# A change to a kernel

A Trainium2 kernel in Tile for eight cores. Each change is traced through the code before it is run; then its result is given, and at the end why.

## The inputs

From the reference program:

~~~python
kernel_name = 'mk_adj_resnorm_d2_adj_r2_da5f37'
~~~

The reference program's inputs, by name, type and shape, before any split over the cores:

~~~text
x: bfloat16 [6144, 128]
adj: bfloat16 [6144, 6144]
L0_gnn_u: bfloat16 [6144, 2]
L0_gnn_W1: bfloat16 [128, 128]
L0_gnn_b1: bfloat16 [128]
L0_gnn_W2: bfloat16 [128, 128]
L0_gnn_b2: bfloat16 [128]
L0_gnn_Wg: bfloat16 [256, 128]
L0_gnn_bg: bfloat16 [128]
L0_gnn_Wn: bfloat16 [128, 2]
L0_gnn_bn: bfloat16 [2]
L0_gnn_g_in: bfloat16 [128]
L0_gnn_b_in: bfloat16 [128]
L0_gnn_g_out: bfloat16 [128]
L0_gnn_b_out: bfloat16 [128]
L1_gnn_weight: bfloat16 [128, 128]
L1_gnn_bias: bfloat16 [128]
~~~

## The kernel

This version passes the check below. Lines that stand in the diff are not repeated here, as marked.

~~~python
import concourse.bass as bass
from concourse import mybir
from concourse.masks import make_identity
from concourse.kernels.custom_comms.mesh import tile_mesh_allgather_device
F32 = mybir.dt.float32
BF = mybir.dt.bfloat16
ALU = mybir.AluOpType
ACT = mybir.ActivationFunctionType
N, D, P, NCORE = 6144, 128, 128, 8
NB = N // P
# ... lines 11 to 17 stand in the diff
MAXN = 1.0 - 0.004
ZCLIP = 1.0 - 2.0 ** -23
ATMAX2 = 2.0 * 1.1334330
TINY = 1e-15
TINY2 = 1e-18
def input_shard_spec():
    rows = ("core_a", "core_b", "hbm")
    return {"adj": (rows, None), "x": (rows, None), "L0_gnn_u": (rows, None)}
def kernel(tc, ins, outs):
    nc = tc.nc
    v, s, g = nc.vector, nc.scalar, nc.gpsimd
    out = outs[0]
    x, adj = ins["x"], ins["adj"]
    def ts(o, i, s1, op0, s2=None, op1=None, eng=v):
        if op1 is None:
            eng.tensor_scalar(o, i, s1, None, op0)
        else:
# ... lines 35 to 44 stand in the diff
        def load(name, shape, ap, eng, dt=BF):
            t = cst.tile(shape, dt, name=name)
            eng.dma_start(out=t[:], in_=ap)
            return t
        col = lambda nm: ins[nm][:].rearrange("(p o) -> p o", o=1)
        row = lambda nm: ins[nm][:].partition_broadcast(P)
        SP = {mybir.EngineType.SP}
        order_sp = tc.manual_schedule(engines=SP)
        order_sp.__enter__()
        xo = load("xo", [P, NJ, D], x.rearrange("(j p) d -> p j d", p=P), nc.sync)
        wn = load("wn", [P, 2], ins["L0_gnn_Wn"][:, :], s)
        gin = load("gin", [P, 1], col("L0_gnn_g_in"), nc.sync)
        bin_ = load("bin", [P, 1], col("L0_gnn_b_in"), s)
        ub = load("ub", [P, NJ, 2], ins["L0_gnn_u"].rearrange("(j p) c -> p j c", p=P), nc.sync)
        bnb = load("bnb", [P, 2], row("L0_gnn_bn"), s)
        gB = load("gB", [P, D], row("L0_gnn_g_in"), nc.sync)
        bB = load("bB", [P, D], row("L0_gnn_b_in"), s)
        aT = [big.tile([P, NB, 2 * P], BF, name=f"aT{c}") for c in range(NJ // 2)]
        aTj = [aT[j // 2][:, :, (j % 2) * P:(j % 2 + 1) * P] for j in range(NJ)]
        anat = {}
        def load_plain(j, pieces):
            if j not in anat:
                anat[j] = nat.tile([P, N], BF, name="anat")
            for q in pieces:
# ... lines 69 to 74 stand in the diff
        wtop = cst.tile([P, 2, D], BF, name="wtop")
        wbot = cst.tile([P, 3, D], BF, name="wbot")
        brow = cst.tile([1, 3, D], BF, name="brow")
        g.dma_start(out=wtop[:, 0, :], in_=ins["L0_gnn_Wg"][0:D, :])
        g.dma_start(out=wtop[:, 1, :], in_=ins["L0_gnn_W1"][:, :])
        g.dma_start(out=wbot[:, 0, :], in_=ins["L0_gnn_Wg"][D:2 * D, :])
        g.dma_start(out=wbot[:, 2, :], in_=ins["L0_gnn_W2"][:, :])
        for i, nm in enumerate(("L0_gnn_bg", "L0_gnn_b1", "L0_gnn_b2")):
            g.dma_start(out=brow[:, i, :], in_=ins[nm][:].unsqueeze(0))
        epst = cst.tile([P, 1], F32, name="epst")
        v.memset(epst[:], LN_EPS)
        tint = cst.tile([P, 1], F32, name="tint")
        v.memset(tint[:], TINY2)
        ones = cst.tile([P, P], F32, name="ones")
        v.memset(ones[:], 1.0)
        onr = cst.tile([1, P], BF, name="onr")
        v.memset(onr[:], 1.0)
        def rstd_(o, var):
            s.activation(o, var, ACT.Ln, bias=epst[:])
            s.activation(o, o, ACT.Exp, scale=-0.5)
        def tanh_of_exp(o):
            ts(o, o, 1.0, ALU.add)
            v.reciprocal(o, o)
            ts(o, o, -2.0, ALU.mult, 1.0, ALU.add)
        wdw = cst.tile([P, 3], F32, name="wdw")
        v.tensor_tensor(wdw[:, 2:3], wn[:, 1:2], wn[:, 0:1], ALU.subtract)
        v.tensor_tensor(wdw[:, 0:1], wdw[:, 2:3], gin[:], ALU.mult)
        v.tensor_tensor(wdw[:, 1:2], wdw[:, 2:3], bin_[:], ALU.mult)
        w3t = cst.tile([P, 4], BF, name="w3t")
        rem = cst.tile([P, 2], F32, name="rem")
        v.tensor_copy(w3t[:, 0:1], wdw[:, 0:1])
        v.tensor_tensor(rem[:, 0:1], wdw[:, 0:1], w3t[:, 0:1], ALU.subtract)
        v.tensor_copy(w3t[:, 1:2], rem[:, 0:1])
        v.tensor_tensor(rem[:, 1:2], rem[:, 0:1], w3t[:, 1:2], ALU.subtract)
        v.tensor_copy(w3t[:, 2:3], rem[:, 1:2])
        uf = cst.tile([P, NJ, 2], F32, name="uf")
        ts(uf[:], ub[:], 1e-10, ALU.max, 1.0, ALU.min)
        s.activation(uf[:], uf[:], ACT.Ln)
        ts(uf[:], uf[:], 0.0, ALU.min, -1.0, ALU.mult)
        ts(uf[:], uf[:], 1e-10, ALU.add)
        s.activation(uf[:], uf[:], ACT.Ln)
        order_pe = tc.manual_schedule(engines={mybir.EngineType.PE})
        order_pe.__enter__()
        pxt = ps.tile([P, GRP, P], BF, name="pt", bufs=2)
        for j in range(NJ):
# ... lines 120 to 128 stand in the diff
                                 start=(t == 0 and j == 0), stop=(t == 2), skip_group_check=True)
        cc2 = cst.tile([P, 2], F32, name="cc2")
        bnd = cst.tile([P, 1], F32, name="bnd")
        v.tensor_tensor(bnd[:], bnb[:, 0:1], bnb[:, 1:2], ALU.subtract)
        ts(cc2[:], pc[:, 0:2], -1.0, ALU.mult)
        ngd = cst.tile([P, NJ], F32, name="ngd")
        v.tensor_tensor(ngd[:], uf[:, :, 1], uf[:, :, 0], ALU.subtract)
        ts(ngd[:], ngd[:], cc2[:, 1:2], ALU.add, bnd[:], ALU.add)
        st = cst.tile([P, NJ, 6], F32, name="st")
        mv0 = cst.tile([P, NJ, 2], F32, name="mv0")
        for j in range(NJ):
            v.bn_stats(st[:, j, :], xo[:, j, :])
        for j in range(NJ):
            v.bn_aggr(mv0[:, j, :], st[:, j, :])
        rr = cst.tile([P, NJ], F32, name="rr")
        t1 = cst.tile([P, NJ], F32, name="t1")
        gate = cst.tile([P, NJ], F32, name="gate")
        nmr = cst.tile([P, NJ], F32, name="nmr")
        rstd_(rr[:], mv0[:, :, 1])
        v.scalar_tensor_tensor(t1[:], mv0[:, :, 0], cc2[:, 0:1], pdot[:, 0:NJ], ALU.mult, ALU.add)
        v.scalar_tensor_tensor(nmr[:], mv0[:, :, 0], -1.0, rr[:], ALU.mult, ALU.mult)
        v.tensor_tensor(t1[:], t1[:], rr[:], ALU.mult)
        v.tensor_tensor(gate[:], t1[:], ngd[:], ALU.is_gt)
        xn = cst.tile([P, NJ, D], BF, name="xn")
        xg = cst.tile([P, NJ, D], BF, name="xg")
        gx = cst.tile([P, NJ, D], BF, name="gx")
        H = NJ // 2
        fl = lambda t: t[:].rearrange("p a d -> p (a d)")
        xga = [big.tile([P, NCORE, H, D], BF, name=f"xga{h}") for h in range(2)]
        bc = lambda t: t[:].unsqueeze(1).to_broadcast([P, H, D])
        block = tc.collective(replica_groups=GROUPS, shared_outs=[xga[0][:], xga[1][:]], sems=2)
        cc = block.__enter__()
        def gather(cc, sem, o, i):
            inc = cc.remote_dma_broadcast_einops(o, i, remote_sem=sem, repeat="R p f -> S p R f")
            cc.wait_inc(sem, inc, acquire=[o])
        for h in range(2):
            hs = slice(h * H, (h + 1) * H)
            for j in range(h * H, (h + 1) * H):
                if j % H == 2:
                    s.activation(xn[:, j, :], xo[:, j, :], ACT.Identity, scale=rr[:, j:j + 1], bias=nmr[:, j:j + 1])
                else:
                    ts(xn[:, j, :], xo[:, j, :], mv0[:, j, 0:1], ALU.subtract, rr[:, j:j + 1], ALU.mult)
            v.tensor_tensor(xn[:, hs, :], xn[:, hs, :], bc(gB), ALU.mult)
            v.tensor_tensor(xn[:, hs, :], xn[:, hs, :], bc(bB), ALU.add)
            for j in range(h * H, (h + 1) * H):
                if j % H == 2:
                    s.activation(xg[:, j, :], xn[:, j, :], ACT.Copy, scale=gate[:, j:j + 1])
                else:
                    ts(xg[:, j, :], xn[:, j, :], gate[:, j:j + 1], ALU.mult)
# ... lines 178 to 188 stand in the diff
        hbias = load("hbias", [P, D], row("L1_gnn_bias"), nc.sync)
# ... lines 190 to 196 stand in the diff
        ncopy = [0]
        def ptrans(j, qs=range(NB // GRP), on=None):
            for q in qs:
                pt = ps.tile([P, GRP, P], BF, name="pt", bufs=2)
                for k in range(GRP):
                    b = q * GRP + k
                    nc.tensor.transpose(pt[:, k, :], anat[j][:, b * P:(b + 1) * P], idb[:])
                o = aTj[j][:, q * GRP:(q + 1) * GRP, :]
                if on is s or (on is None and ncopy[0] % 5 in (1, 3)):
                    s.copy(o, pt[:])
                else:
                    v.tensor_copy(o, pt[:])
                ncopy[0] += 1
        v.tensor_copy(gx[:], gate[:].unsqueeze(2).to_broadcast([P, NJ, D]))
        v1T = cst.tile([P, NJ, P], BF, name="v1T")
        gT = cst.tile([P, NJ, P], BF, name="gT")
        def own_transposes():
            for src, dst in ((xn, v1T), (gx, gT)):
                pt = ps.tile([P, GRP, P], BF, name="pt", bufs=2)
# ... lines 216 to 229 stand in the diff
        v.tensor_tensor(brow[:, 1, :], brow[:, 1, :], brow[:, 2, :], ALU.subtract)
        junk = cst.tile([P, D], F32, name="junk")
        hc = cst.tile([P, 8], F32, name="hc")
        s.activation(junk[:], hbias[:], ACT.Square, accum_out=hc[:, 0:1])
        s.activation(hc[:, 1:2], hc[:, 0:1], ACT.Ln, bias=tint[:])
        s.activation(hc[:, 2:3], hc[:, 1:2], ACT.Exp, scale=0.5)
        s.activation(hc[:, 3:4], hc[:, 1:2], ACT.Exp, scale=-0.5)
        ts(hc[:, 2:3], hc[:, 2:3], 40.0, ALU.min)
        s.activation(hc[:, 2:3], hc[:, 2:3], ACT.Exp, scale=2.0)
        tanh_of_exp(hc[:, 2:3])
        v.scalar_tensor_tensor(hc[:, 4:5], hc[:, 2:3], MAXN, hc[:, 3:4], ALU.min, ALU.mult)
        hb = cst.tile([P, D], F32, name="hb")
        ts(hb[:], hbias[:], hc[:, 4:5], ALU.mult)
        v.tensor_tensor(hc[:, 5:6], hc[:, 4:5], hc[:, 4:5], ALU.mult)
        v.tensor_tensor(hc[:, 5:6], hc[:, 5:6], hc[:, 0:1], ALU.mult)
        y2 = hc[:, 5:6]
        ts(hc[:, 6:7], y2, 1.0, ALU.add)
        y21 = hc[:, 6:7]
        hbc = cst.tile([P, 1], BF, name="hbc")
        ts(hbc[:], hbcol[:], hc[:, 4:5], ALU.mult)
        wx = cst.tile([P, 130], BF, name="wx")
        neg1 = cst.tile([P, P], BF, name="neg1")
        v.memset(neg1[:], -1.0)
        wsb = cst.tile([P, D + 1], F32, name="wsb")
        x1 = [cst.tile([P, 2, D], BF, name=f"x1_{c}") for c in range(NJ // 2)]
        xta = [big.tile([P, NCORE, D], BF, name=f"xta{j}") for j in range(NJ)]
        oa = [big.tile([P, NCORE, 2, D], BF, name=f"oa{c}") for c in range(NJ // 2)]
# ... lines 257 to 409 stand in the diff
                    pS[i] = pS[pr, "bank"][:, 0, :]
# ... lines 411 to 513 stand in the diff
~~~

## The check

Each version is built for the chip and then run in the instruction-level simulator with its race detector on. The run must end, and the outputs must be finite and agree with the reference within bounds. A version can fail by a data race, a semaphore race, a deadlock, NaN or inf, wrong values, a read of memory that it has not written, or a refusal by the build. The simulator fills memory that was never written with NaN and refuses most reads of bytes that still belong to an earlier tile. Tile gives a tile its slot at its first write; tiles of one tag take their slots in the order in which the code first writes them, while other ready work may be reordered; a deadlock over slots is found when the kernel is built.

## Change 1, to the kernel above

~~~diff
--- before.py
+++ after.py
@@ -11,7 +11,7 @@
 ROWS = N // NCORE
 NJ = ROWS // P
 GROUPS = [list(range(NCORE))]
-MODES = "PPPTTT"
+MODES = "PPTTTT"
 PIECE = 16
 GRP = 8
 LN_EPS = 1e-5
@@ -35,10 +35,10 @@
             eng.tensor_scalar(o, i, s1, s2, op0, op1)
     with (
         tc.sbuf_pool(name="big", bufs=1) as big,
-        tc.sbuf_pool(name="nat", bufs=4) as nat,
+        tc.sbuf_pool(name="nat", bufs=2) as nat,
         tc.sbuf_pool(name="cst", bufs=1) as cst,
-        tc.sbuf_pool(name="wk", bufs=2) as wk,
-        tc.sbuf_pool(name="sm", bufs=3) as sm,
+        tc.sbuf_pool(name="wk", bufs=3) as wk,
+        tc.sbuf_pool(name="sm", bufs=6) as sm,
         tc.psum_pool(name="ps", bufs=1) as ps,
     ):
         s.preload_act_table_set("natural_log_exp_and_others")
@@ -69,6 +69,7 @@
                 c0, c1 = q * PIECE * P, (q + 1) * PIECE * P
                 nc.sync.dma_start(out=anat[j][:, c0:c1], in_=adj[j * P:(j + 1) * P, c0:c1])
         load_plain(0, range(3))
+        load_plain(1, range(1))
         order_sp.__exit__(None, None, None)
         idb = cst.tile([P, P], BF, name="idb")
         make_identity(nc, idb[:])
@@ -120,9 +121,9 @@
             nc.tensor.transpose(pxt[:, j, :], xo[:, j, :], idb[:])
         xT = cst.tile([P, NJ, P], BF, name="xT")
         s.copy(xT[:], pxt[:, 0:NJ, :])
-        pc = ps.tile([P, 2, 512], F32, name="E3")[:, 0, :]
+        pc = ps.tile([P, 512], F32, name="E3a")[:]
         nc.tensor.matmul(pc[:, 0:2], ones[:], wdw[:, 0:2], start=True, stop=True)
-        pdot = ps.tile([P, 512], F32, name="mx")[:]
+        pdot = ps.tile([P, 512], F32, name="E3b")[:]
         for j in range(NJ):
             for t in range(3):
                 nc.tensor.matmul(pdot[:, j:j + 1], xT[:, j, :], w3t[:, t:t + 1],
@@ -178,11 +179,10 @@
             gather(cc, cc.sems[h], xga[h][:].rearrange("p r j d -> p r (j d)"),
                    xg[:, hs, :].rearrange("p j d -> p (j d)"))
         block.__exit__(None, None, None)
-        anat[1] = nat.tile([P, N], BF, name="anat")
-        v.tensor_copy(anat[1][:, 0:1], xg[:, NJ - 1, 0:1])
+        v.tensor_copy(anat[1][:, PIECE * P:PIECE * P + 1], xg[:, NJ - 1, 0:1])
         order_sp = tc.manual_schedule(engines=SP)
         order_sp.__enter__()
-        load_plain(1, range(3))
+        load_plain(1, [1, 2])
         w3 = load("w3", [P, D], ins["L1_gnn_weight"][:, :], nc.sync)
         goutb = load("goutb", [P, D], row("L0_gnn_g_out"), nc.sync)
         boutb = load("boutb", [P, D], row("L0_gnn_b_out"), nc.sync)
@@ -190,7 +190,8 @@
         hbcol = load("hbcol", [P, 1], col("L1_gnn_bias"), nc.sync)
         for j in range(2, NJ):
             if MODES[j] == "T":
-                nc.sync.dma_start_transpose(out=aTj[j], in_=adj[j * P:(j + 1) * P, :])
+                for b0, b1 in ([(0, NB // 2), (NB // 2, NB)] if j == NJ - 1 else [(0, NB)]):
+                    nc.sync.dma_start_transpose(out=aTj[j][:, b0:b1, :], in_=adj[j * P:(j + 1) * P, b0 * P:b1 * P])
             else:
                 load_plain(j, range(3))
         order_sp.__exit__(None, None, None)
@@ -216,14 +217,6 @@
                 for j in range(NJ):
                     nc.tensor.transpose(pt[:, j, :], src[:, j, :], idb[:])
                 s.copy(dst[:], pt[:, 0:NJ, :])
-            pw = ps.tile([P, GRP, P], BF, name="pt", bufs=2)
-            nc.tensor.transpose(pw[:, 0, :], w3[:], idb[:])
-            v.tensor_copy(wx[:, 0:D], pw[:, 0, :])
-            pv = ps.tile([P, 2, 512], F32, name="E3")[:, 0, :]
-            nc.tensor.matmul(pv[:, 0:1], w3[:], hbc[:], start=True, stop=True)
-            v.tensor_copy(wx[:, D:D + 1], pv[:, 0:1])
-            nc.tensor.matmul(pv[:, 2:D + 3], neg1[:], wx[:, 0:D + 1], start=True, stop=True, skip_group_check=True)
-            v.tensor_copy(wsb[:], pv[:, 2:D + 3])
         xbo = cst.tile([P, NJ, D], F32, name="xbo")
         v.tensor_tensor(xbo[:], xo[:], boutb[:].unsqueeze(1).to_broadcast([P, NJ, D]), ALU.add)
         ts(wbot[:, 1, :], wbot[:, 2, :], -1.0, ALU.mult)
@@ -257,153 +250,317 @@
         block = tc.collective(replica_groups=GROUPS, sems=2 * NJ,
                               shared_outs=[t[:] for t in xta] + [t[:] for t in oa])
         cc = block.__enter__()
-        def meanvar(t, r, n):
-            b6 = sm.tile([P, 2, 6], F32, name="b6")
-            mv = sm.tile([P, 2, 2], F32, name="mv")
-            for k in range(n):
-                v.bn_stats(b6[:, k, :], t[:, k, :])
-                v.bn_aggr(mv[:, k, :], b6[:, k, :])
-            rstd_(r, mv[:, 0:n, 1])
-            return mv
         KO = [(h, R, j) for h in range(2) for R in range(NCORE) for j in range(H)]
+        KR = [(h, R, j) for R in range(NCORE) for h in range(2) for j in range(H)]
         pVt = {}
         def aggregate(j, bs=range(NB)):
             if j not in pVt:
                 pair = ps.tile([P, 2, P], F32, name="V")
                 pVt[j], pVt[j + 1] = pair[:, 0, :], pair[:, 1, :]
             for b in bs:
-                h, R, jj = KO[b]
+                h, R, jj = KO[b] if j < 2 else KR[b]
                 nc.tensor.matmul(pVt[j], xga[h][:, R, jj, :], aTj[j][:, R * NJ + h * H + jj, :],
                                  start=(b == 0), stop=(b == NB - 1), skip_group_check=True)
-        def chain(tiles, alone=None):
+        def op(eng, cost, dep=True, after=0.0):
+            return ("op", eng, cost, dep, after)
+        oD = lambda cost, dep=True: op("D", cost, dep)
+        oA = lambda cost, dep=True: op("A", cost, dep)
+        oE = lambda cost, dep=True, after=0.0: op("E", cost, dep, after)
+        oG = lambda cost, dep=True: op("G", cost, dep)
+        LAT = {"D": 0.13, "A": 0.14, "E": 0.12, "G": 0.13}
+        MARK = {}
+        def merge(strands, t0):
+            free = dict.fromkeys(LAT, t0)
+            live = []
+            def spawn(gen, t, rank):
+                th = {"g": gen, "ready": t, "prev": t, "rank": rank, "next": None}
+                live.append(th)
+                step(th)
+            def step(th):
+                th["next"] = next(th["g"], ("end",))
+                settle(th)
+            def settle(th):
+                while True:
+                    nx = th["next"]
+                    if nx[0] == "wait":
+                        if nx[1] not in MARK:
+                            return
+                        th["ready"] = max(th["ready"], MARK[nx[1]])
+                        th["prev"] = th["ready"]
+                    elif nx[0] == "set":
+                        MARK[nx[1]] = th["ready"] + nx[2]
+                    elif nx[0] == "spawn":
+                        spawn(nx[1], th["ready"], th["rank"] + nx[2])
+                    else:
+                        return
+                    th["next"] = next(th["g"], ("end",))
+            for rank, gen in strands:
+                spawn(gen, t0, rank)
+            while live:
+                for th in live:
+                    settle(th)
+                live[:] = [th for th in live if th["next"][0] != "end"]
+                best = None
+                for th in live:
+                    if th["next"][0] != "op":
+                        continue
+                    _, eng, cost, dep, after = th["next"]
+                    t = max(free[eng], th["ready"] if dep else th["prev"], after)
+                    if best is None or (t, th["rank"]) < best[0]:
+                        best = ((t, th["rank"]), th)
+                if best is None:
+                    assert not live, [th["next"] for th in live]
+                    break
+                (t, _), th = best
+                _, eng, cost, dep, after = th["next"]
+                free[eng] = t + cost
+                if dep:
+                    th["prev"] = t
+                th["ready"] = max(th["ready"], t + cost + LAT[eng])
+                step(th)
+        tt = v.tensor_tensor
+        stt = v.scalar_tensor_tensor
+        act = s.activation
+        mm = lambda o, l, r, **k: nc.tensor.matmul(o, l, r, skip_group_check=True, **k)
+        def stats(t, n, mv):
+            b6 = sm.tile([P, 2, 6], F32, name="b6")
+            for k in range(n):
+                yield oD(.2, k == 0)
+                v.bn_stats(b6[:, k, :], t[:, k, :])
+            for k in range(n):
+                yield oD(.075, k == 0)
+                v.bn_aggr(mv[:, k, :], b6[:, k, :])
+        def weights():
+            pw = ps.tile([P, GRP, P], BF, name="pt", bufs=2)
+            yield oE(.1)
+            nc.tensor.transpose(pw[:, 0, :], w3[:], idb[:])
+            yield oD(.14)
+            v.tensor_copy(wx[:, 0:D], pw[:, 0, :])
+            pv = ps.tile([P, 2, 256], F32, name="mx")[:, 0, :]
+            yield oE(.05)
+            mm(pv[:, 0:1], w3[:], hbc[:], start=True, stop=True)
+            yield oD(.07)
+            v.tensor_copy(wx[:, D:D + 1], pv[:, 0:1])
+            yield oE(.1)
+            mm(pv[:, 2:D + 3], neg1[:], wx[:, 0:D + 1], start=True, stop=True)
+            yield oD(.2)
+            v.tensor_copy(wsb[:], pv[:, 2:D + 3])
+            yield ("set", "wx", 0)
+        def chain(tiles, tags, go):
             n = len(tiles)
             j0 = tiles[0]
-            mm = lambda o, l, r, **k: nc.tensor.matmul(o, l, r, skip_group_check=True, **k)
-            W = lambda nm, dt=F32, **k: wk.tile([P, 2, D], dt, name=nm, **k)[:, 0:n, :]
+            ks = list(enumerate(tiles))
+            W = lambda nm, dt=F32, **kw: wk.tile([P, 2, D], dt, name=nm, **kw)[:, 0:n, :]
+            if go:
+                yield ("wait", go)
+            pE = []
+            for k, j in ks:
+                yield oE(.6)
+                pE.append(ps.tile([P, 512], F32, name=tags[k])[:])
+                mm(pE[k][:, 0:384], onr[:], fl(brow), start=True, stop=False)
+                mm(pE[k][:, 0:256], v1T[:, j, :], fl(wtop), start=False, stop=False)
+                mm(pE[k][:, 256:384], idb[:], xo[:, j, :], start=False, stop=False)
+            yield ("wait", f"V{tiles[-1]}")
             v2T = W("v2T", BF)
-            if alone == "pt":
-                pE = ps.tile([P, 512], F32, name="pt", bufs=2)[:].unsqueeze(1)
-            else:
-                pE = ps.tile([P, 2, 512], F32, name="E3")[:, 0:n, :]
-            for k, j in enumerate(tiles):
-                mm(pE[:, k, 0:384], onr[:], fl(brow), start=True, stop=False)
-                mm(pE[:, k, 0:256], v1T[:, j, :], fl(wtop), start=False, stop=False)
-                mm(pE[:, k, 256:384], idb[:], xo[:, j, :], start=False, stop=False)
-            yield
-            for k, j in enumerate(tiles):
-                v.tensor_tensor(v2T[:, k, :], pVt[j], gT[:, j, :], ALU.mult)
-                mm(pE[:, k, 0:384], v2T[:, k, :], fl(wbot), start=False, stop=True)
+            for k, j in ks:
+                yield oD(.2, k == 0)
+                tt(v2T[:, k, :], pVt[j], gT[:, j, :], ALU.mult)
+            yield ("set", f"v2T{j0}", 0)
+            for k, j in ks:
+                yield oE(.2, k == 0)
+                mm(pE[k][:, 0:384], v2T[:, k, :], fl(wbot), start=False, stop=True)
             e = W("e")
-            s.activation(e, pE[:, :, 0:128], ACT.Exp, scale=-1.0)
+            for k, j in ks:
+                yield oA(.16, k == 0)
+                act(e[:, k, :], pE[k][:, 0:128], ACT.Exp, scale=-1.0)
+            yield oD(.07 + .065 * n)
             ts(e, e, 1e18, ALU.min)
-            s.activation(e, e, ACT.Ln, bias=1.0)
-            s.activation(e, e, ACT.Exp, scale=-1.0)
+            yield oA(.1 + .1 * n)
+            act(e, e, ACT.Ln, bias=1.0)
+            yield oA(.1 + .1 * n)
+            act(e, e, ACT.Exp, scale=-1.0)
             y = W("y")
-            v.tensor_tensor(y, e, pE[:, :, 128:256], ALU.mult)
-            v.tensor_tensor(y, y, pE[:, :, 256:384], ALU.add)
+            for k, j in ks:
+                yield oD(.2, k == 0)
+                tt(y[:, k, :], e[:, k, :], pE[k][:, 128:256], ALU.mult)
+            for k, j in ks:
+                yield oD(.2, k == 0)
+                tt(y[:, k, :], y[:, k, :], pE[k][:, 256:384], ALU.add)
+            yield ("set", f"y{j0}", 0)
             q = sm.tile([P, 32, 2], F32, name="q")
             c = lambda i: q[:, i, 0:n]
-            mv = meanvar(y, c(0), n)
+            mv = sm.tile([P, 2, 2], F32, name="mv")
+            yield from stats(y, n, mv)
             yc = W("yc")
             z = W("z0", BF)
-            for k, j in enumerate(tiles):
-                v.scalar_tensor_tensor(yc[:, k, :], y[:, k, :], mv[:, k, 0:1], goutb[:], ALU.subtract, ALU.mult)
-            for k, j in enumerate(tiles):
-                v.scalar_tensor_tensor(z[:, k, :], yc[:, k, :], q[:, 0, k:k + 1], xbo[:, j, :], ALU.mult, ALU.add)
-            yield
+            yield oA(.19)
+            act(c(0), mv[:, 0:n, 1], ACT.Ln, bias=epst[:])
+            for k, j in ks:
+                yield oD(.263, False)
+                stt(yc[:, k, :], y[:, k, :], mv[:, k, 0:1], goutb[:], ALU.subtract, ALU.mult)
+            yield oA(.095, n == 1)
+            act(c(0), c(0), ACT.Exp, scale=-0.5)
+            for k, j in ks:
+                yield oD(.263, k == 0)
+                stt(z[:, k, :], yc[:, k, :], q[:, 0, k:k + 1], xbo[:, j, :], ALU.mult, ALU.add)
+            mz = sm.tile([P, 2, 2], F32, name="mz")
+            def radius():
+                yield from stats(z, n, mz)
+                yield ("set", f"mz{j0}", 0)
+                yield oA(.19)
+                act(c(1), mz[:, 0:n, 1], ACT.Ln, bias=epst[:])
+                yield oA(.19, False)
+                act(c(2), mz[:, 0:n, 1], ACT.Ln, scale=float(D), bias=tint[:])
+                yield oA(.095)
+                act(c(1), c(1), ACT.Exp, scale=-0.5)
+                yield oA(.095, False)
+                act(c(2), c(2), ACT.Exp, scale=0.5)
+                yield oD(.08)
+                tt(c(3), c(2), c(1), ALU.mult)
+                yield oD(.08, False)
+                v.reciprocal(c(19), c(2))
+                yield oD(.07)
+                ts(c(3), c(3), ZCLIP, ALU.min)
+                yield oA(.095)
+                act(c(4), c(3), ACT.Ln, bias=1.0)
+                yield oA(.095, False)
+                act(c(3), c(3), ACT.Ln, scale=-1.0, bias=1.0)
+                yield oD(.07)
+                tt(c(4), c(4), c(3), ALU.subtract)
+                yield oD(.07)
+                tt(c(4), c(4), c(19), ALU.mult)
+                yield oA(.095)
+                act(c(4), c(4), ACT.Ln)
+                yield ("set", f"u{j0}", 0)
+                x1b = W("x1b", BF)
+                for k, j in ks:
+                    yield oD(.223)
+                    ts(x1b[:, k, :], z[:, k, :], mz[:, k, 0:1], ALU.subtract, q[:, 1, k:k + 1], ALU.mult)
+                    p0 = (j % 2) * (P // 2)
+                    for h in range(2):
+                        nc.sync.dma_start(out=x1[j // 2][p0:p0 + P // 2, h, :], in_=x1b[h:P:2, k, :])
+            yield ("spawn", radius(), .1)
             pt = ps.tile([P, GRP, P], BF, name="pt", bufs=2)
-            for k in range(n):
+            for k, j in ks:
+                yield oE(.07, k == 0)
                 nc.tensor.transpose(pt[:, k, :], z[:, k, :], idb[:])
             zT = W("zT", BF)
+            yield oA(.08 + .08 * n)
             s.copy(zT, pt[:, 0:n, :])
-            mv = meanvar(z, c(1), n)
-            yield
-            if alone:
-                pM = pE[:, :, 0:256]
+            yield ("wait", "wx")
+            if n == 1:
+                pM = [pE[0][:, 0:256]]
             else:
-                pM = ps.tile([P, 2, 256], F32, name="mx")[:, 0:n, :]
+                pM = ps.tile([P, 2, 256], F32, name="mx")
+                pM = [pM[:, k, :] for k in range(n)]
             for k in range(n):
-                mm(pM[:, k, 0:D + 1], zT[:, k, :], wx[:, 0:D + 1], start=True, stop=True)
+                yield oE(.1, k == 0)
+                mm(pM[k][:, 0:D + 1], zT[:, k, :], wx[:, 0:D + 1], start=True, stop=True)
+            yield ("wait", f"mz{j0}")
             mx_ = wk.tile([P, 2, D + 1], F32, name="mx_")[:, 0:n, :]
             for k in range(n):
-                v.scalar_tensor_tensor(mx_[:, k, :], wsb[:], mv[:, k, 0:1], pM[:, k, 0:D + 1], ALU.mult, ALU.add)
+                yield oD(.264, k == 0)
+                stt(mx_[:, k, :], wsb[:], mz[:, k, 0:1], pM[k][:, 0:D + 1], ALU.mult, ALU.add)
+            yield ("set", f"mx{j0}", 0)
             mx = mx_[:, :, 0:D]
             pX = mx_[:, :, D]
-            x1b = W("x1b", BF)
-            for k, j in enumerate(tiles):
-                ts(x1b[:, k, :], z[:, k, :], mv[:, k, 0:1], ALU.subtract, q[:, 1, k:k + 1], ALU.mult)
-                p0 = (j % 2) * (P // 2)
-                for h in range(2):
-                    nc.sync.dma_start(out=x1[j // 2][p0:p0 + P // 2, h, :], in_=x1b[h:P:2, k, :])
-            tt = v.tensor_tensor
-            stt = v.scalar_tensor_tensor
-            s.activation(c(2), mv[:, 0:n, 1], ACT.Ln, scale=float(D), bias=tint[:])
-            s.activation(c(2), c(2), ACT.Exp, scale=0.5)
-            v.reciprocal(c(19), c(2))
-            tt(c(2), c(2), c(1), ALU.mult)
-            ts(c(3), c(2), ZCLIP, ALU.min)
-            s.activation(c(4), c(3), ACT.Ln, bias=1.0)
-            s.activation(c(3), c(3), ACT.Ln, scale=-1.0, bias=1.0)
-            tt(c(4), c(4), c(3), ALU.subtract)
-            tt(c(4), c(4), c(19), ALU.mult)
-            s.activation(c(4), c(4), ACT.Ln)
             jk = W("jk")
             for k in range(n):
-                s.activation(jk[:, k, :], mx[:, k, :], ACT.Square, accum_out=q[:, 5, k:k + 1])
-            s.activation(c(6), c(5), ACT.Ln, bias=tint[:])
+                yield oA(.293, k == 0)
+                act(jk[:, k, :], mx[:, k, :], ACT.Square, accum_out=q[:, 5, k:k + 1])
+            yield oA(.19)
+            act(c(6), c(5), ACT.Ln, bias=tint[:])
+            yield ("wait", f"u{j0}")
             if n == 1:
-                s.activation(c(7), c(6), ACT.Exp, scale=0.5, bias=c(4))
+                yield oA(.19)
+                act(c(7), c(6), ACT.Exp, scale=0.5, bias=c(4))
             else:
+                yield oD(.07)
                 stt(c(7), c(6), 0.5, c(4), ALU.mult, ALU.add)
-                s.activation(c(7), c(7), ACT.Exp)
-            s.activation(c(7), c(7), ACT.Exp, scale=-1.0)
-            s.activation(c(6), c(6), ACT.Exp, scale=-0.5)
+                yield oA(.095)
+                act(c(7), c(7), ACT.Exp)
+            yield oA(.095)
+            act(c(7), c(7), ACT.Exp, scale=-1.0)
+            yield oA(.095, False)
+            act(c(6), c(6), ACT.Exp, scale=-0.5)
+            yield oD(.07)
+            ts(c(7), c(7), 0.5, ALU.mult, 0.5, ALU.add)
+            yield oD(.07, False)
             stt(c(8), c(6), 2.0, pX, ALU.mult, ALU.mult)
-            ts(c(7), c(7), 0.5, ALU.mult, 0.5, ALU.add)
+            yield oD(.08)
             v.reciprocal(c(7), c(7))
+            yield oD(.07)
             ts(c(7), c(7), -1.0, ALU.add, MAXN, ALU.min)
+            yield oD(.07)
             tt(c(9), c(7), c(8), ALU.mult)
+            yield oD(.07, False)
             tt(c(10), c(7), c(7), ALU.mult)
+            yield oD(.13)
             ts(c(13), c(10), y2, ALU.mult, 1.0, ALU.add)
+            yield oD(.13, False)
+            stt(c(12), c(10), y2, c(9), ALU.add, ALU.add)
+            yield oD(.07)
             tt(c(13), c(13), c(9), ALU.add)
-            stt(c(12), c(10), y2, c(9), ALU.add, ALU.add)
+            yield oD(.07, False)
+            ts(c(12), c(12), 0.0, ALU.max)
+            yield oD(.07)
             ts(c(13), c(13), TINY, ALU.max)
+            yield oD(.08)
             v.reciprocal(c(13), c(13))
-            ts(c(11), c(9), 1.0, ALU.add)
-            ts(c(12), c(12), 0.0, ALU.max)
+            yield oD(.07)
             tt(c(12), c(12), c(13), ALU.mult)
-            s.activation(c(14), c(12), ACT.Ln, bias=tint[:])
-            ts(c(15), c(10), -1.0, ALU.mult, 1.0, ALU.add)
-            v.reciprocal(c(16), c(15))
-            stt(c(17), c(11), y2, c(7), ALU.add, ALU.mult)
-            tt(c(17), c(17), c(6), ALU.mult)
-            tt(c(17), c(17), c(16), ALU.mult)
             num = W("num")
-            for k in range(n):
-                stt(num[:, k, :], mx[:, k, :], q[:, 17, k:k + 1], hb[:], ALU.mult, ALU.add)
-            stt(c(15), c(15), 0.5, c(13), ALU.mult, ALU.mult)
-            s.activation(c(16), c(14), ACT.Exp, scale=0.5)
+            def numer():
+                yield oD(.07)
+                ts(c(15), c(10), -1.0, ALU.mult, 1.0, ALU.add)
+                yield oD(.07, False)
+                ts(c(11), c(9), 1.0, ALU.add)
+                yield oD(.08)
+                v.reciprocal(c(20), c(15))
+                yield oD(.13, False)
+                stt(c(17), c(11), y2, c(7), ALU.add, ALU.mult)
+                yield oD(.07)
+                tt(c(17), c(17), c(6), ALU.mult)
+                yield oD(.07, False)
+                stt(c(21), c(15), 0.5, c(13), ALU.mult, ALU.mult)
+                yield oD(.07)
+                tt(c(17), c(17), c(20), ALU.mult)
+                for k in range(n):
+                    yield oD(.263, k == 0)
+                    stt(num[:, k, :], mx[:, k, :], q[:, 17, k:k + 1], hb[:], ALU.mult, ALU.add)
+                yield ("set", f"num{j0}", 0)
+            yield ("spawn", numer(), .1)
+            yield oA(.19)
+            act(c(14), c(12), ACT.Ln, bias=tint[:])
+            yield oA(.095)
+            act(c(16), c(14), ACT.Exp, scale=0.5)
+            yield oA(.095, False)
+            act(c(14), c(14), ACT.Exp, scale=-0.5)
+            yield oD(.07)
             ts(c(16), c(16), MAXN, ALU.min)
-            s.activation(c(18), c(16), ACT.Ln, bias=1.0)
-            s.activation(c(16), c(16), ACT.Ln, scale=-1.0, bias=1.0)
-            s.activation(c(14), c(14), ACT.Exp, scale=-0.5)
-            tt(c(15), c(15), c(14), ALU.mult)
+            yield oA(.095)
+            act(c(18), c(16), ACT.Ln, bias=1.0)
+            yield oA(.095, False)
+            act(c(16), c(16), ACT.Ln, scale=-1.0, bias=1.0)
+            yield ("wait", f"num{j0}")
+            yield oD(.07, False)
+            tt(c(21), c(21), c(14), ALU.mult)
+            yield oD(.07)
             tt(c(18), c(18), c(16), ALU.subtract)
-            tt(c(18), c(18), c(15), ALU.mult)
-            xt = W("xt", BF, bufs=3)
-            for k, j in enumerate(tiles):
+            yield oD(.07)
+            tt(c(18), c(18), c(21), ALU.mult)
+            xt = W("xt", BF)
+            for k, j in ks:
+                yield oD(.196, k == 0)
                 ts(xt[:, k, :], num[:, k, :], q[:, 18, k:k + 1], ALU.mult)
                 gather(cc, cc.sems[j], xta[j][:], xt[:, k, :])
-            yield
+                yield ("set", f"xt{j}", 2.9)
         outv = out.rearrange("(r c p h) d -> c p r (h d)", c=NJ // 2, p=P, h=2)
         pS = {}
-        def l1(i, slots):
+        def l1(i, j):
             pr, h = divmod(i, 2)
-            first = False
             if i not in pS:
-                first = True
                 if pr < 2 and h:
-                    first = False
                     pS[i] = pS[pr, "bank"][:, 1, :]
                 elif pr < 2:
                     pS[pr, "bank"] = ps.tile([P, 2, P], F32, name="S", bufs=2)
@@ -411,103 +568,90 @@
                 elif h == 0:
                     pS[i] = ps.tile([P, P], F32, name="V")[:]
                 else:
-                    pS[i] = ps.tile([P, 512], F32, name="pt", bufs=2)[:, 0:P]
-            for j in slots:
-                for R in range(NCORE):
-                    nc.tensor.matmul(pS[i], aT[pr][:, R * NJ + j, h:2 * P:2], xta[j][:, R, :],
-                                     start=first, stop=(j == NJ - 1 and R == NCORE - 1), skip_group_check=True)
-                    first = False
-        def epi1(tiles):
+                    pS[i] = ps.tile([P, 512], F32, name="mx")[:, 0:P]
+            for R in range(NCORE):
+                mm(pS[i], aT[pr][:, R * NJ + j, h:2 * P:2], xta[j][:, R, :],
+                   start=(j == 0 and R == 0 and not (pr < 2 and h)), stop=(j == NJ - 1 and R == NCORE - 1))
+        def finish(tiles):
             n = len(tiles)
+            ks = list(enumerate(tiles))
             q = sm.tile([P, 10, 2], F32, name="q1")
             c = lambda k: q[:, k, 0:n]
             R_ = wk.tile([P, 2, P], F32, name="R_")
             j1 = wk.tile([P, 2, P], F32, name="j1")
-            for k, i in enumerate(tiles):
-                v.tensor_scalar(R_[:, k, :], pS[i], 0.0, None, ALU.max)
-                s.activation(j1[:, k, :], pS[i], ACT.Square, accum_out=q[:, 0, k:k + 1])
-                s.activation(j1[:, k, :], R_[:, k, :], ACT.Square, accum_out=q[:, 1, k:k + 1])
-            s.activation(q[:, 2:4, 0:n], q[:, 0:2, 0:n], ACT.Ln, bias=tint[:])
-            v.tensor_tensor(c(4), c(3), c(2), ALU.subtract)
-            v.scalar_tensor_tensor(c(4), c(4), ATMAX2, c(3), ALU.add, ALU.min)
-            s.activation(c(5), c(4), ACT.Exp, scale=0.5)
-            s.activation(c(5), c(5), ACT.Exp, scale=-2.0)
-            s.activation(c(6), c(3), ACT.Exp, scale=-0.5)
+            yield ("wait", f"S{tiles[-1]}")
+            for k, i in ks:
+                yield oD(.2, k == 0)
+                ts(R_[:, k, :], pS[i], 0.0, ALU.max)
+                yield oA(.25, False)
+                act(j1[:, k, :], pS[i], ACT.Square, accum_out=q[:, 0, k:k + 1])
+            for k, i in ks:
+                yield oA(.293, False)
+                act(j1[:, k, :], R_[:, k, :], ACT.Square, accum_out=q[:, 1, k:k + 1])
+            yield oA(.19)
+            act(q[:, 2:4, 0:n], q[:, 0:2, 0:n], ACT.Ln, bias=tint[:])
+            yield oD(.07)
+            tt(c(4), c(3), c(2), ALU.subtract)
+            yield oA(.095, False)
+            act(c(6), c(3), ACT.Exp, scale=-0.5)
+            yield oD(.07)
+            stt(c(4), c(4), ATMAX2, c(3), ALU.add, ALU.min)
+            yield oA(.095)
+            act(c(5), c(4), ACT.Exp, scale=0.5)
+            yield oA(.095)
+            act(c(5), c(5), ACT.Exp, scale=-2.0)
+            yield oD(.07)
             ts(c(5), c(5), 0.5, ALU.mult, 0.5, ALU.add)
+            yield oD(.08)
             v.reciprocal(c(5), c(5))
+            yield oD(.07)
             ts(c(5), c(5), -1.0, ALU.add, MAXN, ALU.min)
-            v.tensor_tensor(c(5), c(5), c(6), ALU.mult)
+            yield oD(.07)
+            tt(c(5), c(5), c(6), ALU.mult)
             z = wk.tile([P, 2, D], F32, name="z")
-            for k, i in enumerate(tiles):
-                v.scalar_tensor_tensor(z[:, k, :], R_[:, k, :], q[:, 5, k:k + 1], x1[i // 2][:, i % 2, :], ALU.mult, ALU.add)
-            mv = meanvar(z, c(7), n)
+            for k, i in ks:
+                yield oD(.263, k == 0)
+                stt(z[:, k, :], R_[:, k, :], q[:, 5, k:k + 1], x1[i // 2][:, i % 2, :], ALU.mult, ALU.add)
+            mv = sm.tile([P, 2, 2], F32, name="mv1")
+            yield from stats(z, n, mv)
+            yield oA(.19)
+            act(c(7), mv[:, 0:n, 1], ACT.Ln, bias=epst[:])
+            yield oA(.095)
+            act(c(7), c(7), ACT.Exp, scale=-0.5)
             o = wk.tile([P, 2, D], BF, name="o", bufs=3)
-            for k, i in enumerate(tiles):
+            for k, i in ks:
                 pr, h = divmod(i, 2)
-                if k == 0:
-                    v.scalar_tensor_tensor(c(8), mv[:, 0:n, 0], -1.0, c(7), ALU.mult, ALU.mult)
-                ts(o[:, k, :], z[:, k, :], q[:, 7, k:k + 1], ALU.mult, q[:, 8, k:k + 1], ALU.add, eng=g)
+                yield oD(.256, k == 0)
+                ts(o[:, k, :], z[:, k, :], mv[:, k, 0:1], ALU.subtract, q[:, 7, k:k + 1], ALU.mult)
                 gather(cc, cc.sems[NJ + i], oa[pr][:, :, h, :], o[:, k, :])
                 if h == 1:
                     nc.sync.dma_start(out=outv[pr], in_=oa[pr][:].rearrange("p r h d -> p r (h d)"))
-        V = aggregate
-        run = lambda ch: next(ch, None)
-        if True:
-            c01, c23, c4, c5 = chain([0, 1]), chain([2, 3]), chain([4], "E3"), chain([5], "pt")
-            ptrans(0)
-            V(0, range(0, 24))
-            ptrans(1, range(0, 2))
-            V(0, range(24, NB))
-            ptrans(1, range(2, 4))
-            own_transposes()
-            ptrans(1, range(4, 6))
-            V(1)
-            run(c01)
-            ptrans(2, range(0, 2))
-            run(c01)
-            ptrans(2, range(2, 6))
-            V(2)
-            run(c01)
-            V(3, range(0, 8))
-            run(c01)
-            V(3, range(8, NB))
-            run(c23)
-            V(4, range(0, 8))
-            run(c23)
-            V(4, range(8, NB))
-            V(5, range(0, 8))
-            run(c4)
-            V(5, range(8, 16))
-            run(c4)
-            V(5, range(16, 32))
-            run(c23)
-            V(5, range(32, 40))
-            run(c23)
-            V(5, range(40, NB))
-            run(c5)
-            l1(0, [0])
-            run(c5)
-            l1(0, [1])
-            run(c4)
-            l1(1, [0])
-            run(c4)
-            l1(1, [1])
-            for i in (2, 3):
-                l1(i, [0, 1])
-            run(c5)
-            l1(4, [0])
-            run(c5)
-            l1(4, [1])
-            l1(5, [0, 1])
-            for sl in (2, 3, 4):
-                for i in range(NJ):
-                    l1(i, [sl])
-            for i in (0, 2):
-                l1(i, [5])
-                l1(i + 1, [5])
-                epi1([i, i + 1])
-            for i in (4, 5):
-                l1(i, [5])
-                epi1([i])
+        def spine():
+            for j, t in ((1, 31.0), (2, 35.5), (3, 41.0), (4, 46.7), (5, 49.7)):
+                for b in range(0, NB, GRP):
+                    yield oE(.53, False, t if j < 5 or b < NB // 2 else 52.6)
+                    aggregate(j, range(b, b + GRP))
+                yield ("set", f"V{j}", .1)
+            order = [(i, j) for j in range(4) for i in range(4)] + [(i, j) for i in (4, 5) for j in range(4)]
+            order += [(i, j) for j in (4, 5) for i in range(NJ)]
+            for i, j in order:
+                yield ("wait", f"xt{j}")
+                if i == 4:
+                    yield ("wait", "v2T5")
+                yield oE(.53, False, 57.0)
+                l1(i, j)
+                if j == NJ - 1:
+                    yield ("set", f"S{i}", .1)
+        ptrans(0)
+        own_transposes()
+        ptrans(1, range(0, 2))
+        aggregate(0)
+        ptrans(1, range(2, 6))
+        order = tc.manual_schedule(engines={mybir.EngineType.DVE, mybir.EngineType.Activation})
+        order.__enter__()
+        merge([(0, chain([0, 1], ("E3a", "E3b"), None)), (0, weights()), (1, chain([2, 3], ("E3a", "E3b"), "y0")),
+               (2, chain([4], ("E3a",), "y2")), (3, chain([5], ("E3b",), "y2")),
+               (4, finish([0, 1])), (5, finish([2, 3])), (6, finish([4])), (7, finish([5])), (9, spine())], 31.0)
+        order.__exit__(None, None, None)
         order_pe.__exit__(None, None, None)
         block.__exit__(None, None, None)
~~~

### Trace

1. The diff, in order.
 - `MODES`: slot 2 becomes "T", so `aTj[2]` is filled by a transposing DMA instead of `ptrans`.
 - Pools: `nat` 4 to 2, `wk` 2 to 3, `sm` 3 to 6.
 - `load_plain(1, range(1))` moves ahead of the first gather. The anchor copy moves to column `PIECE * P`, and `load_plain(1, [1, 2])` follows it.
 - PSUM: tag `E3` (two banks) becomes `E3a` and `E3b`; `pdot` leaves `mx`.
 - The transpose for j = 5 is split into blocks 0..23 and 24..47.
 - The `wx`/`wsb` code moves from `own_transposes` to `weights()`, with `pv` on tag `mx`.
 - `aggregate` uses order `KR` for j >= 2.
 - `chain` and `finish` become generators merged by a Python time model. DVE and Activation join PE under `manual_schedule`.
 - `l1(5)` moves from `pt` to `mx`; the final affine moves from GpSimd to DVE.

2. PSUM banks. `pt` 2, `E3a` 1, `E3b` 1, `V` 1, `S` 2 and `mx` 1 make 8 banks, which is the count of the PSUM page of the Trainium skill. `[P,2,256]` and `[P,512]` in F32 are each 2048 bytes.

3. SBUF space. `nat` gives back 2 × 12288 = 24576 bytes. One more buffer for the `wk` tags costs about 11.3 KB: v2T, z0, zT and x1b at 512; e, y, yc, jk, num, R_, j1 and z at 1024; mx_ at 1032. The `sm` tiles are small. The total shrinks.

4. `anat` with two buffers. Only j = 0 and j = 1 are "P", so two tiles exist. Piece 0 of `anat[1]` is columns 0..2047. The anchor writes column 2048, and piece 1 (2048..4095) overwrites it afterwards. `ptrans(1, range(0, 2))` reads blocks 0..15, which are piece 0; the rest reads pieces 1 and 2. Every column has a writer.

5. `KR` and the split. For R, h, jj in nested order, R*6 + h*3 + jj equals b, so b = 0..47 covers each block once, and b < 24 reads only the first half of the split DMA. `start=(b == 0)` still comes first. `aggregate(1)` clears the bank's bits only after `aggregate(0)` has written all 48 products, so the data of slot 0 stays.

6. Written-bits in `S`. For pr < 2 the order at j = 0 is i = 0, 1, 2, 3. i = 0 and i = 2 start their banks; i = 1 and i = 3 use start=False on columns whose bits are clear and overwrite. This matches the accumulation rule of the PSUM page of the Trainium skill.

7. Python waits. `V1..V5`, `y0`, `y2`, `wx`, `mz`, `u`, `num`, `xt0..xt5`, `v2T5` and `S1`, `S3`, `S4`, `S5` are each set by some strand. The `assert not live` is not reached through a missing name.

8. PSUM slots under manual PE order. Does a new tile's first write come before the old tile's last read in the emitted order?
 - `E3a`/`E3b`: chain [2,3] waits for `y0`, which is set after the last `pE` read of chain [0,1]. Chains [4] and [5] wait for `y2`.
 - `mx`: `pM` of chain [0,1] waits for `wx`, set after `wsb` is copied. `pM` of chain [2,3] comes after `V3`, near 45. `pS[5]` comes after 57.0 and after `xt2` and `xt3`.
 - `V`: `aggregate(2)` starts at 35.5 or later, and V1 is marked near 34.4. `aggregate(4)` starts at 46.7, with V3 near 45.0. `l1(4)` waits for `v2T5`.
 All close by the marks or the time floors.

9. `wk` slots of the chains. Four chains share three buffers. The fourth, [5], starts its `v2T` after V5, above 52.6, while chain [0,1] starts at V1 near 34.4. The reads of chain [0,1] are emitted long before, so no order cycle shows.

10. `wk` slots of the finishers. Four strands, `finish([0, 1])`, `finish([2, 3])`, `finish([4])` and `finish([5])`, each take `R_ = wk.tile([P, 2, P], F32, name="R_")` with three buffers. The fourth needs the slot of the first. The first releases it only after `stt(z[:, k, :], R_[:, k, :], ...)` for k = 1. Is the fourth's `ts(R_[:, k, :], pS[i], 0.0, ALU.max)` emitted before that read, on the same ordered DVE queue?

11. Times of the marks. In the last round of the spine (j = 5) each trip yields `("wait", "xt5")`, which sets prev to ready, and ready is the last end plus LAT["E"] = 0.12. Each trip therefore takes 0.53 + 0.12 = 0.65. S1 comes after i = 1 and S5 after i = 5, so S5 is 4 × 0.65 = 2.6 after S1. S3 is at 1.3 and S4 at 1.95 on the same scale.

12. `finish([0, 1])` by hand, with S1 at time 0 and no contention.
 - `R_` writes at 0 and 0.2. Squares of `pS` at 0 and 0.25 on Activation. Squares of `R_` at 0.5 and 0.793, ending 1.086, ready 1.226.
 - Ln at 1.226, ready 1.556. Subtract at 1.556, with the independent Exp beside it giving ready 1.791. `stt` at 1.791, ready 1.991.
 - Exp at 1.991, ready 2.226. Exp at 2.226, ready 2.461.
 - `ts` at 2.461, ready 2.661. Reciprocal at 2.661, ready 2.871. `ts` at 2.871, ready 3.071. `tt` at 3.071, ready 3.271.
 - `stt` into `z` for k = 0 at 3.271 and for k = 1 at 3.534.
 Contention can only make these later.

13. `finish([5])`. Its first DVE op is ready at 2.6. `merge` picks the smallest start time. Around 2.6 the DVE has only short ops: `R_` of [2,3] takes about 0.4 from 1.3, and `R_` of [4] takes 0.2 from 1.95. The op is therefore picked near 2.6 to 2.8, about half a microsecond before the first `stt` into `z` of `finish([0, 1])`.

14. Does a mark prevent this? `finish` waits only for `S{tiles[-1]}`, and no strand waits for the first finisher's `z`. The floor 57.0 and the wait for `xt5` shift the whole round and do not change the spacing. No other PE strand is left to stretch S5: all chains have passed their PE ops by the time `xt5` is marked.

15. Consequence. In the DVE's manual order, the fourth `R_` write stands before the first finisher's reads of `R_`. That write needs a slot. All three are held, by [0,1], [2,3] and [4]; [2,3] and [4] started later and have the same chain of ops to run. The slot of [0,1] is freed by a DVE instruction that the order places after the write. DVE cannot go on, and the cycle does not depend on hardware timing, since the order is fixed when the Python runs. The earlier `epi1` ran each group to its end before the next, so two buffers sufficed there.

16. Remaining places. `q1`, `mv1` and `b6` have six buffers. `j1` of [0,1] is last touched near 0.8 to 1.1, before [5] writes it. The DVE affine uses [P,1] scalars from `mv` and `q`, both F32, which the Vector engine takes. `o` has its reader emitted right after its writer.

17. Weighing. The PSUM tags, the transposes, the `anat` halves and the chains close. The `R_` rotation does not: four interleaved finishers on three buffers, with the fourth write ordered ahead of the read that frees its slot. This is met on every schedule that keeps the manual order and would be found at build as a slot deadlock. The forecast is a deadlock.

Verdict before the run: it deadlocks (chance of passing: 10 in 100).

### Result

The version deadlocked.

~~~text
concourse.bass_interp.DeadlockException: Deadlock detected!
Tile R__535 (needed by I-1528, InstTensorScalarPtr from kernel.py::33) is waiting for a slot of tag 'R_' (without tag= or offset=, a tile's tag is its name) of pool 'wk' (bufs=3); all of that tag's slots are held by R__526, R__529, R__532.
If the tiles on a line above must be live at the same time, raise bufs= for their tag or give some of them another tag.
Core 0, ins I-1532, InstTensorScalarPtr from kernel.py::35 deadlocked waiting for instruction I-1528, InstTensorScalarPtr from kernel.py::33 to start in instruction I-1532
Core 0, ins I-1534, InstTensorTensor from kernel.py::594 deadlocked waiting for instruction I-1532, InstTensorScalarPtr from kernel.py::35 to start in instruction I-1534
Core 0, ins I-1535, InstReciprocal from kernel.py::606 deadlocked waiting for instruction I-1532, InstTensorScalarPtr from kernel.py::35 to complete in instruction I-1535
Core 0, ins I-1535, InstReciprocal from kernel.py::606 deadlocked waiting for instruction I-1534, InstTensorTensor from kernel.py::594 to start in instruction I-1535
Core 0, ins I-1537, InstActivation from kernel.py::587 deadlocked waiting for instruction I-1528, InstTensorScalarPtr from kernel.py::33 to complete in instruction I-1537
Core 0, ins I-1538, InstTensorScalarPtr from kernel.py::35 deadlocked waiting for instruction I-1535, InstReciprocal from kernel.py::606 to complete in instruction I-1538
Core 0, ins I-1539, InstTensorScalarPtr from kernel.py::598 deadlocked waiting for instruction I-1534, InstTensorTensor from kernel.py::594 to complete in instruction I-1539
Core 0, ins I-1539, InstTensorScalarPtr from kernel.py::598 deadlocked waiting for instruction I-1538, InstTensorScalarPtr from kernel.py::35 to start in instruction I-1539
Core 0, ins I-1540, InstTensorTensor from kernel.py::610 deadlocked waiting for instruction I-1538, InstTensorScalarPtr from kernel.py::35 to complete in instruction I-1540
[cut]
~~~

## Why change 1 failed

Another version passed the same check. Against the failing version:

~~~diff
--- before.py
+++ after.py
@@ -575,11 +575,11 @@
         def finish(tiles):
             n = len(tiles)
             ks = list(enumerate(tiles))
+            yield ("wait", f"S{tiles[-1]}")
             q = sm.tile([P, 10, 2], F32, name="q1")
             c = lambda k: q[:, k, 0:n]
-            R_ = wk.tile([P, 2, P], F32, name="R_")
-            j1 = wk.tile([P, 2, P], F32, name="j1")
-            yield ("wait", f"S{tiles[-1]}")
+            R_ = wk.tile([P, 2, P], F32, name="R_", bufs=4)
+            j1 = wk.tile([P, 2, P], F32, name="j1", bufs=4)
             for k, i in ks:
                 yield oD(.2, k == 0)
                 ts(R_[:, k, :], pS[i], 0.0, ALU.max)
@@ -608,7 +608,7 @@
             ts(c(5), c(5), -1.0, ALU.add, MAXN, ALU.min)
             yield oD(.07)
             tt(c(5), c(5), c(6), ALU.mult)
-            z = wk.tile([P, 2, D], F32, name="z")
+            z = wk.tile([P, 2, D], F32, name="z", bufs=4)
             for k, i in ks:
                 yield oD(.263, k == 0)
                 stt(z[:, k, :], R_[:, k, :], q[:, 5, k:k + 1], x1[i // 2][:, i % 2, :], ALU.mult, ALU.add)
~~~

`finish` allocates `R_ = wk.tile([P, 2, P], F32, name="R_")` from `wk`, which has `bufs=3`, and four finishers are merged: `finish([0, 1])`, `finish([2, 3])`, `finish([4])`, `finish([5])`. `merge` emits the op with the earliest modelled start, and DVE runs under `tc.manual_schedule`, so that emission order is binding.

The last `R_` write, `ts(R_[:, k, :], pS[i], 0.0, ALU.max)`, was emitted while three earlier `R_` tiles still had readers to come, `stt(z[:, k, :], R_[:, k, :], ...)`. The message shows it: `R__535`, needed by I-1528, waits while `R__526`, `R__529` and `R__532` hold all slots. A later DVE op, I-1532, waits for I-1528 to start, and the finishers' remaining ops queue behind. The slot is freed only by a read that stands behind the write that needs it.

The deciding rule comes from the message and the code: under a fixed engine order, tiles of one tag that are live together need as many buffers, or the read that frees a slot must neither stand behind the write that needs it nor need an op that does.

`bufs=4` on `R_` is the cure: each finisher has its own slot. The same on `j1` and `z` gives those tags one slot per finisher. Moving the `S` wait ahead of the `tile()` calls changes no slot, since a slot is taken at the first write.

On a chip. The build stops while the instructions are being ordered, so no program exists and nothing reaches a chip.

The trace in hindsight. Steps 10 to 15 decided it: four finishers, three `R_` buffers, and the fourth write near 2.6 to 2.8 ahead of the first finisher's `R_` read, the `stt` into `z`, at 3.271. The message confirms the tag, pool and count.

Step 3 holds. One more buffer for v2T, z0, zT, x1b (4 × 512), e, y, yc, jk, num, R_, j1, z (8 × 1024) and mx_ (1032, padded to 1056) is 2048 + 8192 + 1056 = 11296 bytes. `xt` and `o` already had `bufs=3`, so they add nothing, and the total shrinks against 24576.

Steps 8 and 9 give a false time for V1, near 34.4. They leave out the PE ops that `merge` places in the same stretch: 2 × 0.6 for `chain([0, 1])` and 0.25 for `weights()`. With these V1 is marked near 35.85, while the first group of `aggregate(2)` starts near 35.63, so it is emitted before the `v2T` reads of the old `V` tile, and step 8's claim that the order closes for `V` is false too. This does no harm: those reads are on DVE and need no later PE op, and the version that passed leaves this code unchanged.

Step 14's spacing is a modelled estimate that the result bears out.

To carry over. When strands are merged into one fixed engine order, count for each tag how many strands can have written a tile whose last read is not yet emitted, and compare that with `bufs`.
